# A change to a kernel

A Trainium2 kernel in Tile for eight cores. Each change is traced through the code before it is run; then its result is given, and at the end why.

## The inputs

From the reference program:

~~~python
kernel_name = 'mk_sandwich_d1_jaxref_r8_2ba04a'
~~~

The reference program's inputs, by name, type and shape, before any split over the cores:

~~~text
L0_attn_x: bfloat16 [4, 256, 512]
L0_attn_wq: bfloat16 [512, 512]
L0_attn_wk: bfloat16 [512, 128]
L0_attn_wv: bfloat16 [512, 128]
L0_attn_wo: bfloat16 [512, 512]
L0_ffn_W_base: bfloat16 [512, 512]
L0_ffn_b_base: bfloat16 [512]
L0_ffn_W_gate: bfloat16 [8, 512]
L0_ffn_A: bfloat16 [8, 16, 512]
L0_ffn_B: bfloat16 [8, 512, 16]
~~~

## The kernel

This version passes the check below.

~~~python
import numpy as np
import ml_dtypes
import concourse.bass as bass
from concourse import mybir
from concourse.libnrt import PhysicalAddress, get_dma_mask_from_physical, logical_to_physical_core_id
BF = mybir.dt.bfloat16
F32 = mybir.dt.float32
ALU = mybir.AluOpType
ACT = mybir.ActivationFunctionType
AX = mybir.AxisListType
EPS = 1e-5
NEG = -1e30
P = 128
def input_shard_spec():
    return {"L0_attn_x": (("core_a", "core_b"), None, None)}
def _rope_np():
    freqs = 1.0 / 10000.0 ** (np.arange(0, 16, 2, dtype=np.float32) / 16)
    ang = np.outer(np.arange(256, dtype=np.float32), freqs)
    return np.cos(ang), np.sin(ang)
def _tables():
    cos, sin = _rope_np()
    d = np.arange(P) % 16
    C = cos[:, d // 2].T
    S = sin[:, d // 2].T
    perm = np.zeros((P, 2, 2, P), np.float32)
    for g in range(2):
        for j in range(4):
            for u in range(2):
                for e in range(16):
                    row = 16 * (4 * g + j)
                    col = 32 * j + 16 * u + e
                    perm[row + e, g, 0, col] = 1.0
                    perm[row + (e ^ 1), g, 1, col] = -1.0 if e % 2 == 0 else 1.0
    shared = np.concatenate([C, S, perm.reshape(P, 512)], axis=1)
    sg = np.where(d % 2 == 0, -1.0, 1.0)[:, None]
    per = []
    for h in range(2):
        toks = 2 * np.arange(P) + h
        half = (np.arange(P) % 32) // 16
        csq = np.where(half[:, None] == 0, C[:, toks], sg * S[:, toks])
        key = np.arange(P)[:, None]
        mA = (key <= toks[None, :64]).astype(np.float32)
        mB = (key + 128 <= toks[None, 64:]).astype(np.float32)
        mq = np.where(np.arange(256)[None, :] <= toks[:, None], 0.0, NEG)
        per.append(np.concatenate([csq, mA, mB, mq], axis=1))
    bf = ml_dtypes.bfloat16
    return shared.astype(bf), np.concatenate(per, axis=0).astype(bf)
def kernel(tc, ins, outs):
    nc = tc.nc
    x, out = ins["L0_attn_x"], outs[0]
    sh_np, per_np = _tables()
    sh_d = nc.inline_tensor(sh_np, name="tab_shared")
    per_d = nc.inline_tensor(per_np, name="tab_per")
    with tc.sbuf_pool(name="w", bufs=1) as wp, tc.psum_pool(name="pp", bufs=2) as pp, \
            tc.psum_pool(name="po", bufs=1) as op_, tc.psum_pool(name="pm", bufs=2) as pm, \
            tc.manual_schedule():
        def sb(name, shape, dt=F32):
            return wp.tile(shape, dt, name=name)
        def pair():
            return pp.tile([P, 1024], F32, name="pair")
        def bank():
            return pm.tile([P, 512], F32, name="bank")
        def bankb():
            return bank()[:].bitcast(BF)
        nc.scalar.preload_act_table_set("natural_log_exp_and_others")
        xt = sb("xt", [P, 2, 512], BF)
        wq = sb("wq", [P, 4, 512], BF)
        wqs = ins["L0_attn_wq"][:, :].rearrange("(p k) n -> p k n", k=4)
        wk = sb("wk", [P, 4, 128], BF)
        wv = sb("wv", [P, 4, 128], BF)
        tab = sb("tab", [P, 1024], BF)
        ptab = sb("ptab", [P, 256], BF)
        nc.sync.dma_start(out=xt[:, 0, :], in_=x[0, 0:128, :])
        nc.scalar.dma_start(out=xt[:, 1, :], in_=x[0, 128:256, :])
        nc.sync.dma_start(out=wq[:, 0:2, :], in_=wqs[:, 0:2, :])
        nc.scalar.dma_start(out=wq[:, 2:4, :], in_=wqs[:, 2:4, :])
        nc.scalar.dma_start(out=wk[:], in_=ins["L0_attn_wk"][:, :].rearrange("(p k) n -> p k n", k=4))
        hs = nc.sync.partition_id() % 2
        ha = nc.scalar.partition_id() % 2
        nc.sync.dma_start(out=ptab[:], in_=per_d[bass.ds(hs * 128, 128), 0:256])
        nc.sync.dma_start(out=tab[:], in_=sh_d[:, :])
        perm = tab[:, 512:1024].rearrange("p (g v c) -> p g v c", g=2, v=2)
        csq, mA, mB = ptab[:, 0:128], ptab[:, 128:192], ptab[:, 192:256]
        wo = sb("wo", [P, 4, 512], BF)
        nc.sync.dma_start(out=wo[:], in_=ins["L0_attn_wo"][:, :].rearrange("(c p) n -> p c n", p=P))
        nc.sync.dma_start(out=wv[:], in_=ins["L0_attn_wv"][:, :].rearrange("(p k) n -> p k n", k=4))
        xw = sb("xw", [P, 512], BF)
        nc.sync.dma_start(out=xw[:], in_=x[0].rearrange("(p two) n -> p two n", two=2)[:, bass.ds(hs, 1), :])
        wb = sb("wb", [P, 4, 512], BF)
        nc.sync.dma_start(out=wb[:], in_=ins["L0_ffn_W_base"][:, :].rearrange("(k p) n -> p k n", p=P))
        aa = sb("aa", [P, 512], BF)
        nc.sync.dma_start(out=aa[:], in_=ins["L0_ffn_A"][:, :, :].rearrange("e r d -> (e r) d"))
        wg = sb("wg", [8, 512], BF)
        nc.sync.dma_start(out=wg[:], in_=ins["L0_ffn_W_gate"][:, :])
        bl = sb("bl", [P, 4, 8, 16], BF)
        for k in range(4):
            nc.sync.dma_start(out=bl[:, k, :, :], in_=ins["L0_ffn_B"][:, :, :].rearrange("e (k p) r -> k p e r", p=P)[k])
        bb = sb("bb", [P, 512], BF)
        nc.sync.dma_start(out=bb[:], in_=ins["L0_ffn_b_base"][:].unsqueeze(0).to_broadcast([P, 512]))
        wz = sb("wz", [P, 512], BF)
        nc.vector.memset(wz[:], 0.0)
        epst = sb("epst", [P, 1])
        nc.vector.memset(epst[:], EPS)
        ones = sb("ones", [P, 2], BF)
        nc.vector.memset(ones[:, 0:1], 1.0)
        nc.vector.memset(ones[:, 1:2], -1.0 / 512)
        ev = [sb(f"ev{r}", [P, 512], BF) for r in range(1, 8)]
        for e in ev:
            nc.vector.memset(e[:], 0.0)
        def dummies(n, m=512):
            t = bank()
            for _ in range(n):
                nc.tensor.matmul(t[:, 0:m], lhsT=wz[:, 0:128], rhs=wz[:, 0:m], start=True, stop=True)
        dummies(9)
        ident = sb("ident", [P, P], BF)
        nc.gpsimd.memset(ident[:], 0.0)
        nc.gpsimd.affine_select(out=ident[:], in_=ident[:], compare_op=ALU.not_equal, fill=1.0, base=0, pattern=[[-1, P]], channel_multiplier=1)
        tie = sb("tie", [P, 136], BF)
        nc.gpsimd.iota(tie[:, 128:136], pattern=[[-1, 8]], base=7, channel_multiplier=0, allow_small_or_imprecise_dtypes=True)
        nc.gpsimd.memset(tie[:, 0:128], 0.0)
        nc.gpsimd.tensor_scalar(out=tie[:], in0=tie[:], scalar1=2.0 ** -16, scalar2=0.0, op0=ALU.mult, op1=ALU.add)
        v1 = sb("v1", [P, 2, 8, 17], BF)
        nc.gpsimd.memset(v1[:, :, :, 16:17], 1.0)
        pB = sb("pB", [P, 4, 8, 128], BF)
        nc.gpsimd.memset(pB[:, :, :, 0:64], 0.0)
        with tc.collective(replica_groups=[list(range(8))], shared_outs=[e[:] for e in ev], sems=7) as cc:
            wqr = sb("wqr", [P, 4, 4, 8, 2, 16], BF)
            def qsrc(k):
                return wq[:, k, :].rearrange("p (a r d) -> p r a d", a=8, r=4)
            def plain(eng, k):
                eng.tensor_copy(out=wqr[:, k, :, :, 0, :], in_=qsrc(k))
            def swap(cp, k, b):
                cp(out=wqr[:, k, :, :, 1, :].rearrange("p r a (i b) -> p r a i b", b=2)[:, :, :, :, b],
                   in_=qsrc(k).rearrange("p r a (i b) -> p r a i b", b=2)[:, :, :, :, 1 - b])
            plain(nc.gpsimd, 0)
            plain(nc.gpsimd, 1)
            sc = nc.scalar.copy
            vc = nc.vector.tensor_copy
            mv1 = [sb(f"mv1{t}", [P, 2]) for t in range(2)]
            rs1 = [sb(f"rs1{t}", [P, 1]) for t in range(2)]
            xn = sb("xn", [P, 2, 512], BF)
            xv = xn[:].rearrange("p t (d k) -> p t k d", k=4)
            xnT = sb("xnT", [P, 4, 256], BF)
            xqT = sb("xqT", [P, 4, 128], BF)
            def stats(t):
                st = sb(f"st{t}", [P, 6])
                nc.vector.bn_stats(st[:], xt[:, t, :])
                nc.vector.bn_aggr(mv1[t][:], st[:])
                ln = sb(f"ln1{t}", [P, 1])
                nc.scalar.activation(out=ln[:], in_=mv1[t][:, 1:2], func=ACT.Ln, bias=epst[:], scale=1.0)
                nc.scalar.activation(out=rs1[t][:], in_=ln[:], func=ACT.Exp, scale=-0.5)
            def normx(t):
                nc.vector.tensor_scalar(out=xn[:, t, :], in0=xt[:, t, :], scalar1=mv1[t][:, 0:1], scalar2=rs1[t][:], op0=ALU.subtract, op1=ALU.mult)
            def tr(t):
                psb = bankb()[:, 0:512].rearrange("p (k n) -> p k n", k=4)
                for k in range(4):
                    nc.tensor.transpose(psb[:, k, :], xv[:, t, k, :], ident[:])
                nc.vector.tensor_copy(out=xnT[:, :, 128 * t:128 * (t + 1)], in_=psb)
                nc.scalar.copy(out=xqT[:, :, 64 * t:64 * t + 64].unsqueeze(3), in_=psb.rearrange("p k (i two) -> p k i two", two=2)[:, :, :, bass.ds(ha, 1)])
            stats(0)
            swap(sc, 0, 0)
            stats(1)
            normx(0)
            plain(nc.vector, 2)
            normx(1)
            swap(sc, 0, 1)
            swap(sc, 1, 0)
            tr(0)
            plain(nc.vector, 3)
            swap(sc, 1, 1)
            tr(1)
            dummies(2)
            swap(vc, 3, 0)
            swap(vc, 3, 1)
            swap(sc, 2, 0)
            swap(sc, 2, 1)
            kp = pair()
            for k in range(4):
                nc.tensor.matmul(kp[:, 0:256], lhsT=wk[:, k, :], rhs=xnT[:, k, :], start=(k == 0), stop=(k == 3))
            kCS = sb("kCS", [P, 2, 256], BF)
            nc.vector.tensor_tensor(out=kCS[:], in0=kp[:, 0:256].unsqueeze(1).to_broadcast([P, 2, 256]), in1=tab[:, 0:512].rearrange("p (v n) -> p v n", v=2), op=ALU.mult)
            q32 = sb("q32", [P, 2, 4, 128], BF)
            k32 = sb("k32", [P, 2, 256], BF)
            qp = pair()
            def qproj(g):
                dst = qp[:, 512 * g:512 * g + 512].rearrange("p (r q) -> p r q", r=4)
                for r in range(4):
                    for k in range(4):
                        nc.tensor.matmul(dst[:, r, :], lhsT=wqr[:, k, r, 4 * g:4 * g + 4].rearrange("p j v d -> p (j v d)"), rhs=xqT[:, k, :], start=(k == 0), stop=(k == 3))
                nc.vector.tensor_tensor(out=q32[:, g, :, :], in0=dst, in1=csq.unsqueeze(1).to_broadcast([P, 4, 128]), op=ALU.mult)
            qproj(0)
            for g in range(2):
                o = kp[:, 512 + 256 * g:768 + 256 * g]
                nc.tensor.matmul(o, lhsT=perm[:, g, 0, :], rhs=kCS[:, 0, :], start=True, stop=False)
                nc.tensor.matmul(o, lhsT=perm[:, g, 1, :], rhs=kCS[:, 1, :], start=False, stop=True)
            nc.scalar.copy(out=k32[:], in_=kp[:, 512:1024].rearrange("p (g n) -> p g n", g=2))
            wom = sb("wom", [P, 4])
            for c in (0, 2):
                wj = sb(f"wj{c}", [P, 512], BF)
                nc.vector.tensor_scalar(out=wj[:], in0=wo[:, c, :], scalar1=-1.0 / 512, scalar2=0.0, op0=ALU.mult, op1=ALU.add, accum_out=wom[:, c:c + 1])
            qproj(1)
            po = op_.tile([P, 1024], F32, name="po")
            pog = po[:].rearrange("p (g n) -> p g n", g=2)
            pA = sb("pA", [P, 4, 8, 128], BF)
            on = sb("on", [P, 2, 2, 128], BF)
            oT = sb("oT", [P, 4, 128], BF)
            rda = sb("rda", [P, 2, 2, 8])
            def sA(i, g):
                t = pair()
                for jj in range(2):
                    js = slice(64 * i + 32 * jj, 64 * i + 32 * jj + 32)
                    nc.tensor.matmul(t[:, 512 * jj:512 * jj + 512], lhsT=k32[js, g, 0:128], rhs=q32[js, g, :, :], start=True, stop=True)
                return t
            def sB(i):
                t = pair()
                for g in range(2):
                    for jj in range(2):
                        js = slice(64 * i + 32 * jj, 64 * i + 32 * jj + 32)
                        nc.tensor.matmul(t[:, 512 * jj + 256 * g:512 * jj + 256 * g + 256], lhsT=k32[js, g, 128:256], rhs=q32[js, g, :, 64:128], start=True, stop=True)
                return t
            def eA(i, g, t, jjs=(0, 2)):
                n = jjs[1] - jjs[0]
                dst = pA[:, 2 * i + jjs[0]:2 * i + jjs[1], 4 * g:4 * g + 4, :]
                nc.scalar.activation(out=dst, in_=t[:, 512 * jjs[0]:512 * jjs[1]].rearrange("p (j r q) -> p j r q", q=128, r=4), func=ACT.Exp, scale=0.25)
                sl = dst[:, :, :, 0:64]
                nc.vector.tensor_tensor(out=sl, in0=sl, in1=mA.unsqueeze(1).unsqueeze(1).to_broadcast([P, n, 4, 64]), op=ALU.mult)
            def eB(i, t):
                dst = pB[:, 2 * i:2 * i + 2, :, 64:128].rearrange("p j h q -> p (j h) q")
                nc.scalar.activation(out=dst, in_=t[:].rearrange("p (h q) -> p h q", q=64), func=ACT.Exp, scale=0.25)
                nc.vector.tensor_tensor(out=dst, in0=dst, in1=mB.unsqueeze(1).to_broadcast([P, 16, 64]), op=ALU.mult)
            def av(j, gs=(0, 1)):
                for g in gs:
                    for r in range(4):
                        o = pog[:, g, 17 * (4 * j + r):17 * (4 * j + r) + 17]
                        nc.tensor.matmul(o, lhsT=pA[:, j, 4 * g + r, :], rhs=v1[:, 0, 4 * g + j, :], start=True, stop=False, skip_group_check=True)
                        nc.tensor.matmul(o, lhsT=pB[:, j, 4 * g + r, :], rhs=v1[:, 1, 4 * g + j, :], start=False, stop=True, skip_group_check=True)
            def flip(i, gs=(0, 1)):
                psb = bankb()[:, 0:256].rearrange("p (g q) -> p g q", g=2)
                for g in gs:
                    nc.tensor.transpose(psb[:, g, :], on[:, g, i, :], ident[:])
                sl = slice(gs[0], gs[-1] + 1)
                nc.vector.tensor_copy(out=oT[:].rearrange("p (g i) q -> p g i q", g=2)[:, sl, i, :], in_=psb[:, sl, :])
            def norm(i, gs=(0, 1)):
                sl, n = slice(gs[0], gs[-1] + 1), len(gs)
                src = pog[:, sl, 136 * i:136 * i + 136].rearrange("p g (h e) -> p g h e", e=17)
                rd = rda[:, i, sl, :].unsqueeze(3)
                nc.vector.reciprocal(rd, src[:, :, :, 16:17])
                nc.vector.tensor_tensor(out=on[:, sl, i, :].rearrange("p g (h e) -> p g h e", e=16), in0=src[:, :, :, 0:16], in1=rd.to_broadcast([P, n, 8, 16]), op=ALU.mult)
                flip(i, gs)
            wbc = sb("wbc", [P, 5, 512], BF)
            agT = sb("agT", [P, 4, 136], BF)
            wmu = sb("wmu", [P, 5])
            def wmean():
                t = bank()
                for dc in range(4):
                    for oc in range(4):
                        nc.tensor.matmul(t[:, dc:dc + 1], lhsT=wb[:, oc, 128 * dc:128 * dc + 128], rhs=ones[:, 1:2], start=(oc == 0), stop=(oc == 3))
                for k in range(4):
                    nc.tensor.matmul(t[:, 4:5], lhsT=bl[:, k, :, :].rearrange("p e r -> p (e r)"), rhs=ones[:, 1:2], start=(k == 0), stop=(k == 3))
                nc.vector.tensor_copy(out=wmu[:], in_=t[:, 0:5])
            def wT(dc):
                psb = bankb()[:, 0:512]
                for oc in range(4):
                    src = wb[:, oc, 128 * dc:128 * dc + 128] if dc < 4 else bl[:, oc, :, :].rearrange("p e r -> p (e r)")
                    nc.tensor.transpose(psb[:, 128 * oc:128 * oc + 128], src, ident[:])
                return psb
            def wTe(dc, psb, act=False):
                if act:
                    nc.scalar.activation(out=wbc[:, dc, :], in_=psb, func=ACT.Identity, bias=wmu[:, dc:dc + 1], scale=1.0)
                else:
                    nc.vector.tensor_scalar(out=wbc[:, dc, :], in0=psb, scalar1=wmu[:, dc:dc + 1], scalar2=None, op0=ALU.add)
            def agx():
                psb = bankb()[:, 0:544].rearrange("p (k n) -> p k n", k=4)
                for dc in range(4):
                    nc.tensor.transpose(psb[:, dc, 0:128], aa[:, 128 * dc:128 * dc + 128], ident[:])
                    nc.tensor.transpose(psb[:, dc, 128:136], wg[:, 128 * dc:128 * dc + 128], ident[0:8, 0:8])
                nc.vector.tensor_copy(out=agT[:], in_=psb)
            woc = sb("woc", [P, 4, 512], BF)
            cur, w = wo[:].rearrange("p (a b) n -> p a b n", b=2)[:, :, 1, :], 256
            while w >= 1:
                nxt = sb(f"wos{w}", [P, 2, w])
                nc.gpsimd.tensor_tensor(out=nxt[:], in0=cur[:, :, 0:w], in1=cur[:, :, w:2 * w], op=ALU.add)
                cur, w = nxt, w // 2
            nc.gpsimd.tensor_scalar(out=wom[:].rearrange("p (a b) -> p a b", b=2)[:, :, 1], in0=cur[:, :, 0], scalar1=-1.0 / 512, scalar2=0.0, op0=ALU.mult, op1=ALU.add)
            for c in (0, 2, 1, 3):
                nc.gpsimd.tensor_scalar(out=woc[:, c, :], in0=wo[:, c, :], scalar1=wom[:, c:c + 1], scalar2=1.0, op0=ALU.add, op1=ALU.mult)
            bsum = sb("bsum", [P, 1])
            bc = sb("bc", [P, 512], BF)
            def bias():
                bj = sb("bj", [P, 512], BF)
                nc.vector.tensor_scalar(out=bj[:], in0=bb[:], scalar1=-1.0 / 512, scalar2=0.0, op0=ALU.mult, op1=ALU.add, accum_out=bsum[:])
                nc.gpsimd.tensor_scalar(out=bc[:], in0=bb[:], scalar1=bsum[:], scalar2=1.0, op0=ALU.add, op1=ALU.mult)
            mvo = sb("mvo", [P, 2])
            xc = sb("xc", [P, 512])
            def own():
                sto = sb("sto", [P, 6])
                nc.vector.bn_stats(sto[:], xw[:])
                nc.vector.bn_aggr(mvo[:], sto[:])
                nc.vector.tensor_scalar(out=xc[:], in0=xw[:], scalar1=mvo[:, 0:1], scalar2=None, op0=ALU.subtract)
            def warm(n):
                for _ in range(n):
                    nc.tensor.matmul(po[:, 272:512], lhsT=wz[:, 0:128], rhs=wz[:, 0:240], start=True, stop=True, skip_group_check=True)
            a00 = sA(0, 0)
            vp = bank()
            for c in range(2):
                for k in range(4):
                    nc.tensor.matmul(vp[:, 128 * c:128 * c + 128], lhsT=xnT[:, k, 128 * c:128 * c + 128], rhs=wv[:, k, :], start=(k == 0), stop=(k == 3))
            nc.vector.tensor_copy(out=v1[:, :, :, 0:16], in_=vp[:, 0:256].rearrange("p (c g d) -> p c g d", c=2, d=16))
            a01 = sA(0, 1)
            eA(0, 0, a00)
            b0 = sB(0)
            agx()
            own()
            eA(0, 1, a01)
            warm(4)
            a10 = sA(1, 0)
            eB(0, b0)
            wmean()
            w0 = wT(0)
            b1 = sB(1)
            warm(4)
            av(0)
            av(1)
            eA(1, 0, a10)
            norm(0)
            a11 = sA(1, 1)
            eB(1, b1)
            wTe(0, w0)
            warm(4)
            av(2, (0,))
            av(3, (0,))
            bias()
            eA(1, 1, a11, (0, 1))
            av(2, (1,))
            eA(1, 1, a11, (1, 2))
            norm(1, (0,))
            warm(2)
            av(3, (1,))
            norm(1, (1,))
            flag = sb("flag", [1, 1], mybir.dt.int32)
            def safe_flag():
                a = sb("fl_a", [P, 32])
                src = rda[:].rearrange("p i g h -> p (i g h)")
                nc.gpsimd.tensor_scalar(out=a[:], in0=src, scalar1=2.0 ** -60, scalar2=None, op0=ALU.is_ge)
                b = sb("fl_b", [P, 32])
                nc.gpsimd.tensor_scalar(out=b[:], in0=src, scalar1=2.0 ** 60, scalar2=None, op0=ALU.is_le)
                c = sb("fl_c", [P, 32], BF)
                nc.gpsimd.tensor_tensor(out=c[:], in0=a[:], in1=b[:], op=ALU.mult)
                return c
            def sq_rstd(src, name, scale=1.0, bias=0.0):
                junk = sb(name + "_junk", [P, 512], BF)
                ss = sb(name + "_ss", [P, 1])
                nc.scalar.activation(out=junk[:], in_=src, func=ACT.Square, scale=scale, accum_out=ss[:])
                ln = sb(name + "_l", [P, 1])
                nc.scalar.activation(out=ln[:], in_=ss[:], func=ACT.Ln, bias=epst[:], scale=1.0 / 512)
                rs = sb(name + "_r", [P, 1])
                nc.scalar.activation(out=rs[:], in_=ln[:], func=ACT.Exp, scale=-0.5, bias=bias)
                return ln, rs
            mine = sb("mine", [P, 512], BF)
            def tail(tag, prep):
                big = pair()
                ps, pr = big[:, 0:512], big[:, 512:1024]
                for i, c in enumerate((0, 2, 1, 3)):
                    nc.tensor.matmul(ps, lhsT=oT[:, c, :], rhs=woc[:, c, :], start=(i == 0), stop=(i == 3))
                if prep:
                    w = [wT(1)]
                    wTe(1, w[0])
                    w.append(wT(2))
                    wTe(2, w[1])
                _, r1 = sq_rstd(ps, tag + "n1")
                u = sb(tag + "u", [P, 512], BF)
                nc.vector.scalar_tensor_tensor(out=u[:], in0=ps, scalar=r1[:], in1=xc[:], op0=ALU.mult, op1=ALU.add)
                ph = pair()
                nc.tensor.matmul(ph[:, 0:136], lhsT=ident[:], rhs=tie[:], start=True, stop=False)
                if prep:
                    w.append(wT(3))
                    wTe(3, w[2], act=True)
                ln2, r2 = sq_rstd(u[:], tag + "n2")
                s2 = sb(tag + "s2", [P, 1])
                nc.scalar.activation(out=s2[:], in_=ln2[:], func=ACT.Exp, scale=0.5)
                uT = sb(tag + "uT", [P, 4, 128], BF)
                psb = bankb()[:, 0:512]
                for k in range(4):
                    nc.tensor.transpose(psb[:, 128 * k:128 * k + 128], u[:, 128 * k:128 * k + 128], ident[:])
                nc.vector.tensor_copy(out=uT[:], in_=psb.rearrange("p (k n) -> p k n", k=4))
                x1 = sb(tag + "x1", [P, 512])
                nc.gpsimd.tensor_scalar(out=x1[:], in0=u[:], scalar1=mvo[:, 0:1], scalar2=1.0, op0=ALU.add, op1=ALU.mult)
                b2 = sb(tag + "b2", [P, 1])
                nc.gpsimd.tensor_scalar(out=b2[:], in0=ln2[:], scalar1=-0.5, scalar2=0.0, op0=ALU.mult, op1=ALU.add)
                ds = sb(tag + "ds", [P, 128], BF)
                nc.gpsimd.tensor_scalar(out=ds[:], in0=ident[:], scalar1=s2[:], scalar2=0.0, op0=ALU.mult, op1=ALU.add)
                for k in range(4):
                    nc.tensor.matmul(ph[:, 0:136], lhsT=uT[:, k, :], rhs=agT[:, k, :], start=False, stop=(k == 3))
                if prep:
                    w.append(wT(4))
                lg = ph[:, 128:136]
                m8 = sb(tag + "m8", [P, 8])
                nc.vector.max(m8[:], lg)
                nb = sb(tag + "nb", [P, 1])
                nc.vector.tensor_scalar(out=nb[:], in0=m8[:, 0:1], scalar1=r2[:], scalar2=-1.0, op0=ALU.mult, op1=ALU.mult)
                e8 = sb(tag + "e8", [P, 8])
                nc.scalar.activation(out=e8[:], in_=lg, func=ACT.Exp, scale=r2[:], bias=nb[:])
                if prep:
                    wTe(4, w[3], act=True)
                em = sb(tag + "em", [P, 8])
                es = sb(tag + "es", [P, 1])
                nc.vector.scalar_tensor_tensor(out=em[:], in0=lg, scalar=m8[:, 1:2], in1=e8[:], op0=ALU.is_ge, op1=ALU.mult, accum_out=es[:])
                nc.vector.reciprocal(es[:], es[:])
                hw = sb(tag + "hw", [P, 8, 16], BF)
                nc.vector.scalar_tensor_tensor(out=hw[:], in0=ph[:, 0:128].rearrange("p (e r) -> p e r", e=8), scalar=es[:], in1=em[:].unsqueeze(2).to_broadcast([P, 8, 16]), op0=ALU.mult, op1=ALU.mult)
                for k in range(4):
                    nc.tensor.matmul(pr, lhsT=uT[:, k, :], rhs=wbc[:, k, :], start=(k == 0), stop=False)
                nc.tensor.matmul(pr, lhsT=ds[:], rhs=bc[:], start=False, stop=False)
                psb = bankb()
                nc.tensor.transpose(psb[:, 0:128], hw[:].rearrange("p e r -> p (e r)"), ident[:])
                hT = sb(tag + "hT", [P, 128], BF)
                nc.vector.tensor_copy(out=hT[:], in_=psb[:, 0:128])
                nc.tensor.matmul(pr, lhsT=hT[:], rhs=wbc[:, 4, :], start=False, stop=True)
                if prep:
                    fc = safe_flag()
                    pf = bank()
                    nc.tensor.matmul(pf[0:1, 0:32], lhsT=ones[:, 0:1], rhs=fc[:], start=True, stop=True)
                    with nc.allow_low_precision(reason="counts up to 4096"):
                        nc.vector.tensor_reduce(out=flag[:], in_=pf[0:1, 0:32], op=ALU.add, axis=AX.X)
                _, r3 = sq_rstd(pr, tag + "n3", scale=r2[:], bias=b2[:])
                nc.vector.scalar_tensor_tensor(out=mine[:], in0=pr, scalar=r3[:], in1=x1[:], op0=ALU.mult, op1=ALU.add)
            tail("", True)
            good = nc.values_load(flag[0:1, 0:1], min_val=0, max_val=32 * P)
            with tc.If(good < 32 * P):
                mq = sb("mq", [P, 256], BF)
                nc.sync.dma_start(out=mq[:], in_=per_d[bass.ds(hs * 128, 128), 256:512])
                for i in range(2):
                    for g in range(2):
                        for h8 in range(8):
                            j, r = 2 * i + h8 // 4, h8 % 4
                            js = slice(32 * j, 32 * j + 32)
                            t = bank()
                            nc.tensor.matmul(t[:, 0:256], lhsT=q32[js, g, r, :], rhs=k32[js, g, :], start=True, stop=True)
                            sm = sb("f_sm", [P, 256])
                            nc.vector.tensor_tensor(out=sm[:], in0=t[:, 0:256], in1=mq[:], op=ALU.add)
                            mx = sb("f_mx", [P, 1])
                            nc.vector.tensor_reduce(out=mx[:], in_=sm[:], op=ALU.max, axis=AX.X)
                            nc.vector.tensor_scalar(out=mx[:], in0=mx[:], scalar1=-0.25, scalar2=None, op0=ALU.mult)
                            pq = sb("f_pq", [P, 256], BF)
                            den = sb("f_den", [P, 1])
                            nc.scalar.activation(out=pq[:], in_=sm[:], func=ACT.Exp, scale=0.25, bias=mx[:], accum_out=den[:])
                            psb = bankb()[:, 0:256]
                            for c in range(2):
                                nc.tensor.transpose(psb[:, 128 * c:128 * c + 128], pq[:, 128 * c:128 * c + 128], ident[:])
                            pT = sb("f_pT", [P, 256], BF)
                            nc.vector.tensor_copy(out=pT[:], in_=psb)
                            o = pog[:, g, 16 * h8:16 * h8 + 16]
                            for c in range(2):
                                nc.tensor.matmul(o, lhsT=pT[:, 128 * c:128 * c + 128], rhs=v1[:, c, 4 * g + j, 0:16], start=(c == 0), stop=(c == 1))
                            nc.vector.reciprocal(den[:], den[:])
                            nc.vector.tensor_scalar(out=on[:, g, i, 16 * h8:16 * h8 + 16], in0=o, scalar1=den[:], scalar2=None, op0=ALU.mult)
                    flip(i)
                tail("f_", False)
            ob = out[:, :, :].rearrange("b (p two) f -> b two p f", two=2)
            def store(eng, r, src):
                eng.dma_start(out=ob[r // 2, r % 2], in_=src[:])
            store(nc.sync, 0, mine)
            for arm in tc.SwitchCoreId([mybir.EngineType.Pool], n=256):
                rank = arm.logical % 8
                phys = [logical_to_physical_core_id(arm.logical - rank + r, arm.node_id_4, trn_type="TRN2") for r in range(8)]
                masks = [get_dma_mask_from_physical(q, phys[0]) for q in phys]
                if rank:
                    pa = PhysicalAddress.from_phys(phys[0])
                    cc.remote_dma(ev[rank - 1][:], mine[:], remote_sem=cc.sems[rank - 1], pid=pa.pnc, routing_id=pa.rid, dma_engine_mask=masks[rank])
                else:
                    cc.wait_entry_barrier(synchronizes=[e[:] for e in ev])
                    for r in range(1, 8):
                        cc.wait_inc(cc.sems[r - 1], bin(masks[r]).count("1"), acquire=[ev[r - 1][:]])
        for n, r in enumerate((1, 2, 4, 3, 6, 5, 7)):
            store(nc.scalar if n % 2 == 0 else nc.sync, r, ev[r - 1])
~~~

## The check

Each version is built for the chip and then run in the instruction-level simulator with its race detector on. The run must end, and the outputs must be finite and agree with the reference within bounds. A version can fail by a data race, a semaphore race, a deadlock, NaN or inf, wrong values, a read of memory that it has not written, or a refusal by the build. The simulator fills memory that was never written with NaN and refuses most reads of bytes that still belong to an earlier tile. Tile gives a tile its slot at its first write; tiles of one tag take their slots in the order in which the code first writes them, while other ready work may be reordered; a deadlock over slots is found when the kernel is built.

## Change 1, to the kernel above

~~~diff
--- before.py
+++ after.py
@@ -1,3 +1,4 @@
+from contextlib import ExitStack
 import numpy as np
 import ml_dtypes
 import concourse.bass as bass
@@ -51,13 +52,17 @@
     sh_np, per_np = _tables()
     sh_d = nc.inline_tensor(sh_np, name="tab_shared")
     per_d = nc.inline_tensor(per_np, name="tab_per")
-    with tc.sbuf_pool(name="w", bufs=1) as wp, tc.psum_pool(name="pp", bufs=2) as pp, \
-            tc.psum_pool(name="po", bufs=1) as op_, tc.psum_pool(name="pm", bufs=2) as pm, \
-            tc.manual_schedule():
+    with tc.sbuf_pool(name="w", bufs=1) as wp, tc.psum_pool(name="po", bufs=1) as op_, \
+            tc.psum_pool(name="pm", bufs=2) as pm, ExitStack() as stack, tc.manual_schedule():
+        pools = {}
+        def psum(name, shape):
+            if "now" in pools:
+                pools.pop("now").close()
+            pools["now"] = stack.enter_context(ExitStack())
+            pool = pools["now"].enter_context(tc.psum_pool(name=name, bufs=4 * 512 // shape[1], reuse_waits="tile"))
+            return lambda: pool.tile(shape, F32, name=name)
         def sb(name, shape, dt=F32):
             return wp.tile(shape, dt, name=name)
-        def pair():
-            return pp.tile([P, 1024], F32, name="pair")
         def bank():
             return pm.tile([P, 512], F32, name="bank")
         def bankb():
@@ -132,8 +137,8 @@
             def swap(cp, k, b):
                 cp(out=wqr[:, k, :, :, 1, :].rearrange("p r a (i b) -> p r a i b", b=2)[:, :, :, :, b],
                    in_=qsrc(k).rearrange("p r a (i b) -> p r a i b", b=2)[:, :, :, :, 1 - b])
-            plain(nc.gpsimd, 0)
-            plain(nc.gpsimd, 1)
+            for k in range(4):
+                plain(nc.gpsimd, k)
             sc = nc.scalar.copy
             vc = nc.vector.tensor_copy
             mv1 = [sb(f"mv1{t}", [P, 2]) for t in range(2)]
@@ -157,96 +162,96 @@
                     nc.tensor.transpose(psb[:, k, :], xv[:, t, k, :], ident[:])
                 nc.vector.tensor_copy(out=xnT[:, :, 128 * t:128 * (t + 1)], in_=psb)
                 nc.scalar.copy(out=xqT[:, :, 64 * t:64 * t + 64].unsqueeze(3), in_=psb.rearrange("p k (i two) -> p k i two", two=2)[:, :, :, bass.ds(ha, 1)])
+            early = psum("pe", [P, 512])
             stats(0)
             swap(sc, 0, 0)
             stats(1)
             normx(0)
-            plain(nc.vector, 2)
             normx(1)
             swap(sc, 0, 1)
             swap(sc, 1, 0)
             tr(0)
-            plain(nc.vector, 3)
+            tr(1)
             swap(sc, 1, 1)
-            tr(1)
             dummies(2)
             swap(vc, 3, 0)
             swap(vc, 3, 1)
+            swap(vc, 2, 1)
             swap(sc, 2, 0)
-            swap(sc, 2, 1)
-            kp = pair()
+            kp, kq = early(), early()
             for k in range(4):
                 nc.tensor.matmul(kp[:, 0:256], lhsT=wk[:, k, :], rhs=xnT[:, k, :], start=(k == 0), stop=(k == 3))
             kCS = sb("kCS", [P, 2, 256], BF)
             nc.vector.tensor_tensor(out=kCS[:], in0=kp[:, 0:256].unsqueeze(1).to_broadcast([P, 2, 256]), in1=tab[:, 0:512].rearrange("p (v n) -> p v n", v=2), op=ALU.mult)
             q32 = sb("q32", [P, 2, 4, 128], BF)
-            k32 = sb("k32", [P, 2, 256], BF)
-            qp = pair()
-            def qproj(g):
-                dst = qp[:, 512 * g:512 * g + 512].rearrange("p (r q) -> p r q", r=4)
-                for r in range(4):
+            k32 = [sb(f"k32{g}", [P, 256], BF) for g in range(2)]
+            qp = [early(), early()]
+            def qproj(g, rs):
+                for r in rs:
                     for k in range(4):
-                        nc.tensor.matmul(dst[:, r, :], lhsT=wqr[:, k, r, 4 * g:4 * g + 4].rearrange("p j v d -> p (j v d)"), rhs=xqT[:, k, :], start=(k == 0), stop=(k == 3))
-                nc.vector.tensor_tensor(out=q32[:, g, :, :], in0=dst, in1=csq.unsqueeze(1).to_broadcast([P, 4, 128]), op=ALU.mult)
-            qproj(0)
+                        nc.tensor.matmul(qp[g][:, 128 * r:128 * r + 128], lhsT=wqr[:, k, r, 4 * g:4 * g + 4].rearrange("p j v d -> p (j v d)"), rhs=xqT[:, k, :], start=(k == 0), stop=(k == 3))
+            def qrope(g):
+                nc.vector.tensor_tensor(out=q32[:, g, :, :], in0=qp[g][:].rearrange("p (r q) -> p r q", r=4), in1=csq.unsqueeze(1).to_broadcast([P, 4, 128]), op=ALU.mult)
+            qproj(0, range(4))
+            kq = [kq, bank()]
             for g in range(2):
-                o = kp[:, 512 + 256 * g:768 + 256 * g]
-                nc.tensor.matmul(o, lhsT=perm[:, g, 0, :], rhs=kCS[:, 0, :], start=True, stop=False)
-                nc.tensor.matmul(o, lhsT=perm[:, g, 1, :], rhs=kCS[:, 1, :], start=False, stop=True)
-            nc.scalar.copy(out=k32[:], in_=kp[:, 512:1024].rearrange("p (g n) -> p g n", g=2))
+                nc.tensor.matmul(kq[g][:, 0:256], lhsT=perm[:, g, 0, :], rhs=kCS[:, 0, :], start=True, stop=False)
+                nc.tensor.matmul(kq[g][:, 0:256], lhsT=perm[:, g, 1, :], rhs=kCS[:, 1, :], start=False, stop=True)
+                nc.scalar.copy(out=k32[g][:], in_=kq[g][:, 0:256])
+            qrope(0)
             wom = sb("wom", [P, 4])
-            for c in (0, 2):
+            def womean(c):
                 wj = sb(f"wj{c}", [P, 512], BF)
                 nc.vector.tensor_scalar(out=wj[:], in0=wo[:, c, :], scalar1=-1.0 / 512, scalar2=0.0, op0=ALU.mult, op1=ALU.add, accum_out=wom[:, c:c + 1])
-            qproj(1)
-            po = op_.tile([P, 1024], F32, name="po")
-            pog = po[:].rearrange("p (g n) -> p g n", g=2)
+            womean(0)
+            womean(2)
+            po = [op_.tile([P, 4, 4, 17], F32, name=f"po{g}") for g in range(2)]
             pA = sb("pA", [P, 4, 8, 128], BF)
             on = sb("on", [P, 2, 2, 128], BF)
             oT = sb("oT", [P, 4, 128], BF)
-            rda = sb("rda", [P, 2, 2, 8])
+            rda = sb("rda", [P, 2, 16])
+            def rows(j):
+                return slice(32 * j, 32 * j + 32)
             def sA(i, g):
                 t = pair()
                 for jj in range(2):
-                    js = slice(64 * i + 32 * jj, 64 * i + 32 * jj + 32)
-                    nc.tensor.matmul(t[:, 512 * jj:512 * jj + 512], lhsT=k32[js, g, 0:128], rhs=q32[js, g, :, :], start=True, stop=True)
+                    js = rows(2 * i + jj)
+                    nc.tensor.matmul(t[:, 512 * jj:512 * jj + 512], lhsT=k32[g][js, 0:128], rhs=q32[js, g, :, :], start=True, stop=True)
                 return t
-            def sB(i):
+            def sB(i, g):
                 t = pair()
-                for g in range(2):
-                    for jj in range(2):
-                        js = slice(64 * i + 32 * jj, 64 * i + 32 * jj + 32)
-                        nc.tensor.matmul(t[:, 512 * jj + 256 * g:512 * jj + 256 * g + 256], lhsT=k32[js, g, 128:256], rhs=q32[js, g, :, 64:128], start=True, stop=True)
+                for jj in range(2):
+                    js = rows(2 * i + jj)
+                    nc.tensor.matmul(t[:, 512 * jj:512 * jj + 256], lhsT=k32[g][js, 128:256], rhs=q32[js, g, :, 64:128], start=True, stop=True)
                 return t
-            def eA(i, g, t, jjs=(0, 2)):
-                n = jjs[1] - jjs[0]
-                dst = pA[:, 2 * i + jjs[0]:2 * i + jjs[1], 4 * g:4 * g + 4, :]
-                nc.scalar.activation(out=dst, in_=t[:, 512 * jjs[0]:512 * jjs[1]].rearrange("p (j r q) -> p j r q", q=128, r=4), func=ACT.Exp, scale=0.25)
-                sl = dst[:, :, :, 0:64]
-                nc.vector.tensor_tensor(out=sl, in0=sl, in1=mA.unsqueeze(1).unsqueeze(1).to_broadcast([P, n, 4, 64]), op=ALU.mult)
-            def eB(i, t):
-                dst = pB[:, 2 * i:2 * i + 2, :, 64:128].rearrange("p j h q -> p (j h) q")
-                nc.scalar.activation(out=dst, in_=t[:].rearrange("p (h q) -> p h q", q=64), func=ACT.Exp, scale=0.25)
-                nc.vector.tensor_tensor(out=dst, in0=dst, in1=mB.unsqueeze(1).to_broadcast([P, 16, 64]), op=ALU.mult)
-            def av(j, gs=(0, 1)):
-                for g in gs:
+            def eA(i, g, t):
+                dst = pA[:, 2 * i:2 * i + 2, 4 * g:4 * g + 4, :]
+                nc.scalar.activation(out=dst, in_=t[:].rearrange("p (j r q) -> p j r q", q=128, r=4), func=ACT.Exp, scale=0.25)
+            def mskA(i, g):
+                sl = pA[:, 2 * i:2 * i + 2, 4 * g:4 * g + 4, 0:64]
+                nc.vector.tensor_tensor(out=sl, in0=sl, in1=mA.unsqueeze(1).unsqueeze(1).to_broadcast([P, 2, 4, 64]), op=ALU.mult)
+            def eB(i, g, t):
+                dst = pB[:, 2 * i:2 * i + 2, 4 * g:4 * g + 4, 64:128]
+                nc.scalar.activation(out=dst, in_=t[:].rearrange("p (j n) -> p j n", j=2)[:, :, 0:256].rearrange("p j (r q) -> p j r q", q=64), func=ACT.Exp, scale=0.25)
+            def mskB(i, g):
+                sl = pB[:, 2 * i:2 * i + 2, 4 * g:4 * g + 4, 64:128]
+                nc.vector.tensor_tensor(out=sl, in0=sl, in1=mB.unsqueeze(1).unsqueeze(1).to_broadcast([P, 2, 4, 64]), op=ALU.mult)
+            def av(i, g, src, c):
+                for j in (2 * i, 2 * i + 1):
                     for r in range(4):
-                        o = pog[:, g, 17 * (4 * j + r):17 * (4 * j + r) + 17]
-                        nc.tensor.matmul(o, lhsT=pA[:, j, 4 * g + r, :], rhs=v1[:, 0, 4 * g + j, :], start=True, stop=False, skip_group_check=True)
-                        nc.tensor.matmul(o, lhsT=pB[:, j, 4 * g + r, :], rhs=v1[:, 1, 4 * g + j, :], start=False, stop=True, skip_group_check=True)
-            def flip(i, gs=(0, 1)):
-                psb = bankb()[:, 0:256].rearrange("p (g q) -> p g q", g=2)
-                for g in gs:
-                    nc.tensor.transpose(psb[:, g, :], on[:, g, i, :], ident[:])
-                sl = slice(gs[0], gs[-1] + 1)
-                nc.vector.tensor_copy(out=oT[:].rearrange("p (g i) q -> p g i q", g=2)[:, sl, i, :], in_=psb[:, sl, :])
-            def norm(i, gs=(0, 1)):
-                sl, n = slice(gs[0], gs[-1] + 1), len(gs)
-                src = pog[:, sl, 136 * i:136 * i + 136].rearrange("p g (h e) -> p g h e", e=17)
-                rd = rda[:, i, sl, :].unsqueeze(3)
-                nc.vector.reciprocal(rd, src[:, :, :, 16:17])
-                nc.vector.tensor_tensor(out=on[:, sl, i, :].rearrange("p g (h e) -> p g h e", e=16), in0=src[:, :, :, 0:16], in1=rd.to_broadcast([P, n, 8, 16]), op=ALU.mult)
-                flip(i, gs)
+                        nc.tensor.matmul(po[g][:, j, r, :], lhsT=src[:, j, 4 * g + r, :], rhs=v1[:, c, 4 * g + j, :], start=(c == 0), stop=(c == 1), skip_group_check=True)
+            def flip(g, iis):
+                psb = bankb()[:, 0:256].rearrange("p (i q) -> p i q", i=2)
+                for i in iis:
+                    nc.tensor.transpose(psb[:, i, :], on[:, g, i, :], ident[:])
+                sl = slice(iis[0], iis[-1] + 1)
+                nc.vector.tensor_copy(out=oT[:, 2 * g + iis[0]:2 * g + iis[-1] + 1, :], in_=psb[:, sl, :])
+            def norm(g, iis):
+                lo, hi = iis[0], iis[-1] + 1
+                src = po[g][:, 2 * lo:2 * hi, :, :].rearrange("p j r e -> p (j r) e")
+                rd = rda[:, g, 8 * lo:8 * hi].unsqueeze(2)
+                nc.vector.reciprocal(rd, src[:, :, 16:17])
+                nc.vector.tensor_tensor(out=on[:, g, lo:hi, :].rearrange("p i (h e) -> p (i h) e", e=16), in0=src[:, :, 0:16], in1=rd.to_broadcast([P, 8 * (hi - lo), 16]), op=ALU.mult)
             wbc = sb("wbc", [P, 5, 512], BF)
             agT = sb("agT", [P, 4, 136], BF)
             wmu = sb("wmu", [P, 5])
@@ -258,8 +263,8 @@
                 for k in range(4):
                     nc.tensor.matmul(t[:, 4:5], lhsT=bl[:, k, :, :].rearrange("p e r -> p (e r)"), rhs=ones[:, 1:2], start=(k == 0), stop=(k == 3))
                 nc.vector.tensor_copy(out=wmu[:], in_=t[:, 0:5])
-            def wT(dc):
-                psb = bankb()[:, 0:512]
+            def wT(dc, mk=None):
+                psb = (mk or bank)()[:].bitcast(BF)[:, 0:512]
                 for oc in range(4):
                     src = wb[:, oc, 128 * dc:128 * dc + 128] if dc < 4 else bl[:, oc, :, :].rearrange("p e r -> p (e r)")
                     nc.tensor.transpose(psb[:, 128 * oc:128 * oc + 128], src, ident[:])
@@ -297,50 +302,67 @@
                 nc.vector.bn_stats(sto[:], xw[:])
                 nc.vector.bn_aggr(mvo[:], sto[:])
                 nc.vector.tensor_scalar(out=xc[:], in0=xw[:], scalar1=mvo[:, 0:1], scalar2=None, op0=ALU.subtract)
-            def warm(n):
-                for _ in range(n):
-                    nc.tensor.matmul(po[:, 272:512], lhsT=wz[:, 0:128], rhs=wz[:, 0:240], start=True, stop=True, skip_group_check=True)
+            qproj(1, (0, 1))
+            pair = psum("pp", [P, 1024])
             a00 = sA(0, 0)
+            b00 = sB(0, 0)
+            qproj(1, (2, 3))
+            qrope(1)
             vp = bank()
             for c in range(2):
                 for k in range(4):
                     nc.tensor.matmul(vp[:, 128 * c:128 * c + 128], lhsT=xnT[:, k, 128 * c:128 * c + 128], rhs=wv[:, k, :], start=(k == 0), stop=(k == 3))
+            eA(0, 0, a00)
+            eB(0, 0, b00)
             nc.vector.tensor_copy(out=v1[:, :, :, 0:16], in_=vp[:, 0:256].rearrange("p (c g d) -> p c g d", c=2, d=16))
+            a10 = sA(1, 0)
+            mskA(0, 0)
+            eA(1, 0, a10)
+            dummies(1)
+            b10 = sB(1, 0)
+            mskB(0, 0)
+            eB(1, 0, b10)
+            agx()
+            av(0, 0, pA, 0)
+            av(0, 0, pB, 1)
             a01 = sA(0, 1)
-            eA(0, 0, a00)
-            b0 = sB(0)
-            agx()
+            mskA(1, 0)
+            eA(0, 1, a01)
             own()
-            eA(0, 1, a01)
-            warm(4)
-            a10 = sA(1, 0)
-            eB(0, b0)
+            b01 = sB(0, 1)
+            mskB(1, 0)
+            eB(0, 1, b01)
             wmean()
-            w0 = wT(0)
-            b1 = sB(1)
-            warm(4)
-            av(0)
-            av(1)
-            eA(1, 0, a10)
-            norm(0)
+            dummies(2)
+            av(1, 0, pA, 0)
+            av(1, 0, pB, 1)
             a11 = sA(1, 1)
-            eB(1, b1)
-            wTe(0, w0)
-            warm(4)
-            av(2, (0,))
-            av(3, (0,))
-            bias()
-            eA(1, 1, a11, (0, 1))
-            av(2, (1,))
-            eA(1, 1, a11, (1, 2))
+            norm(0, (0, 1))
+            mskA(0, 1)
+            eA(1, 1, a11)
+            flip(0, (0, 1))
+            b11 = sB(1, 1)
+            mskB(0, 1)
+            eB(1, 1, b11)
+            dummies(2)
+            av(0, 1, pA, 0)
+            av(0, 1, pB, 1)
+            mskA(1, 1)
+            late = psum("pt", [P, 512])
+            w = [wT(0, late), wT(1, late)]
+            wTe(0, w[0], act=True)
+            wTe(1, w[1], act=True)
             norm(1, (0,))
-            warm(2)
-            av(3, (1,))
+            mskB(1, 1)
+            av(1, 1, pA, 0)
+            av(1, 1, pB, 1)
+            flip(1, (0,))
             norm(1, (1,))
+            flip(1, (1,))
             flag = sb("flag", [1, 1], mybir.dt.int32)
             def safe_flag():
                 a = sb("fl_a", [P, 32])
-                src = rda[:].rearrange("p i g h -> p (i g h)")
+                src = rda[:].rearrange("p g h -> p (g h)")
                 nc.gpsimd.tensor_scalar(out=a[:], in0=src, scalar1=2.0 ** -60, scalar2=None, op0=ALU.is_ge)
                 b = sb("fl_b", [P, 32])
                 nc.gpsimd.tensor_scalar(out=b[:], in0=src, scalar1=2.0 ** 60, scalar2=None, op0=ALU.is_le)
@@ -358,41 +380,51 @@
                 return ln, rs
             mine = sb("mine", [P, 512], BF)
             def tail(tag, prep):
-                big = pair()
-                ps, pr = big[:, 0:512], big[:, 512:1024]
-                for i, c in enumerate((0, 2, 1, 3)):
-                    nc.tensor.matmul(ps, lhsT=oT[:, c, :], rhs=woc[:, c, :], start=(i == 0), stop=(i == 3))
+                ps, pr = late(), bank()
+                ps, pr = ps[:], pr[:]
+                for c in range(4):
+                    nc.tensor.matmul(ps, lhsT=oT[:, c, :], rhs=woc[:, c, :], start=(c == 0), stop=(c == 3))
                 if prep:
-                    w = [wT(1)]
-                    wTe(1, w[0])
-                    w.append(wT(2))
-                    wTe(2, w[1])
+                    w.append(wT(2, late))
+                    wTe(2, w[2])
+                    w.append(wT(3, late))
+                    wTe(3, w[3])
+                    bias()
+                    dummies(4)
                 _, r1 = sq_rstd(ps, tag + "n1")
                 u = sb(tag + "u", [P, 512], BF)
-                nc.vector.scalar_tensor_tensor(out=u[:], in0=ps, scalar=r1[:], in1=xc[:], op0=ALU.mult, op1=ALU.add)
-                ph = pair()
+                uT = sb(tag + "uT", [P, 4, 128], BF)
+                for i in range(2):
+                    sl = slice(256 * i, 256 * i + 256)
+                    nc.vector.scalar_tensor_tensor(out=u[:, sl], in0=ps[:, sl], scalar=r1[:], in1=xc[:, sl], op0=ALU.mult, op1=ALU.add)
+                ph = late()
                 nc.tensor.matmul(ph[:, 0:136], lhsT=ident[:], rhs=tie[:], start=True, stop=False)
-                if prep:
-                    w.append(wT(3))
-                    wTe(3, w[2], act=True)
-                ln2, r2 = sq_rstd(u[:], tag + "n2")
+                sa, sb_ = sb(tag + "sa", [P, 1]), sb(tag + "sb", [P, 1])
+                junk = sb(tag + "junk", [P, 512], BF)
+                nc.scalar.activation(out=junk[:, 0:256], in_=u[:, 0:256], func=ACT.Square, accum_out=sa[:])
+                nc.gpsimd.tensor_scalar(out=sa[:], in0=sa[:], scalar1=1.0 / 512, scalar2=EPS, op0=ALU.mult, op1=ALU.add)
+                nc.scalar.activation(out=junk[:, 256:512], in_=u[:, 256:512], func=ACT.Square, accum_out=sb_[:])
+                ln2 = sb(tag + "ln2", [P, 1])
+                r2 = sb(tag + "r2", [P, 1])
                 s2 = sb(tag + "s2", [P, 1])
+                nc.scalar.activation(out=ln2[:], in_=sb_[:], func=ACT.Ln, bias=sa[:], scale=1.0 / 512)
+                nc.scalar.activation(out=r2[:], in_=ln2[:], func=ACT.Exp, scale=-0.5)
                 nc.scalar.activation(out=s2[:], in_=ln2[:], func=ACT.Exp, scale=0.5)
-                uT = sb(tag + "uT", [P, 4, 128], BF)
-                psb = bankb()[:, 0:512]
-                for k in range(4):
-                    nc.tensor.transpose(psb[:, 128 * k:128 * k + 128], u[:, 128 * k:128 * k + 128], ident[:])
-                nc.vector.tensor_copy(out=uT[:], in_=psb.rearrange("p (k n) -> p k n", k=4))
-                x1 = sb(tag + "x1", [P, 512])
-                nc.gpsimd.tensor_scalar(out=x1[:], in0=u[:], scalar1=mvo[:, 0:1], scalar2=1.0, op0=ALU.add, op1=ALU.mult)
+                for i in range(2):
+                    psb = late()[:].bitcast(BF)[:, 0:256]
+                    for k in range(2):
+                        nc.tensor.transpose(psb[:, 128 * k:128 * k + 128], u[:, 256 * i + 128 * k:256 * i + 128 * k + 128], ident[:])
+                    nc.vector.tensor_copy(out=uT[:, 2 * i:2 * i + 2, :], in_=psb.rearrange("p (k n) -> p k n", k=2))
                 b2 = sb(tag + "b2", [P, 1])
                 nc.gpsimd.tensor_scalar(out=b2[:], in0=ln2[:], scalar1=-0.5, scalar2=0.0, op0=ALU.mult, op1=ALU.add)
                 ds = sb(tag + "ds", [P, 128], BF)
                 nc.gpsimd.tensor_scalar(out=ds[:], in0=ident[:], scalar1=s2[:], scalar2=0.0, op0=ALU.mult, op1=ALU.add)
+                x1 = sb(tag + "x1", [P, 512])
+                nc.gpsimd.tensor_scalar(out=x1[:], in0=u[:], scalar1=mvo[:, 0:1], scalar2=1.0, op0=ALU.add, op1=ALU.mult)
                 for k in range(4):
                     nc.tensor.matmul(ph[:, 0:136], lhsT=uT[:, k, :], rhs=agT[:, k, :], start=False, stop=(k == 3))
                 if prep:
-                    w.append(wT(4))
+                    w.append(wT(4, late))
                 lg = ph[:, 128:136]
                 m8 = sb(tag + "m8", [P, 8])
                 nc.vector.max(m8[:], lg)
@@ -401,7 +433,7 @@
                 e8 = sb(tag + "e8", [P, 8])
                 nc.scalar.activation(out=e8[:], in_=lg, func=ACT.Exp, scale=r2[:], bias=nb[:])
                 if prep:
-                    wTe(4, w[3], act=True)
+                    wTe(4, w[4], act=True)
                 em = sb(tag + "em", [P, 8])
                 es = sb(tag + "es", [P, 1])
                 nc.vector.scalar_tensor_tensor(out=em[:], in0=lg, scalar=m8[:, 1:2], in1=e8[:], op0=ALU.is_ge, op1=ALU.mult, accum_out=es[:])
@@ -429,13 +461,13 @@
             with tc.If(good < 32 * P):
                 mq = sb("mq", [P, 256], BF)
                 nc.sync.dma_start(out=mq[:], in_=per_d[bass.ds(hs * 128, 128), 256:512])
-                for i in range(2):
-                    for g in range(2):
+                for g in range(2):
+                    for i in range(2):
                         for h8 in range(8):
                             j, r = 2 * i + h8 // 4, h8 % 4
                             js = slice(32 * j, 32 * j + 32)
                             t = bank()
-                            nc.tensor.matmul(t[:, 0:256], lhsT=q32[js, g, r, :], rhs=k32[js, g, :], start=True, stop=True)
+                            nc.tensor.matmul(t[:, 0:256], lhsT=q32[js, g, r, :], rhs=k32[g][js, :], start=True, stop=True)
                             sm = sb("f_sm", [P, 256])
                             nc.vector.tensor_tensor(out=sm[:], in0=t[:, 0:256], in1=mq[:], op=ALU.add)
                             mx = sb("f_mx", [P, 1])
@@ -449,12 +481,12 @@
                                 nc.tensor.transpose(psb[:, 128 * c:128 * c + 128], pq[:, 128 * c:128 * c + 128], ident[:])
                             pT = sb("f_pT", [P, 256], BF)
                             nc.vector.tensor_copy(out=pT[:], in_=psb)
-                            o = pog[:, g, 16 * h8:16 * h8 + 16]
+                            o = po[g][:, j, r, 0:16]
                             for c in range(2):
                                 nc.tensor.matmul(o, lhsT=pT[:, 128 * c:128 * c + 128], rhs=v1[:, c, 4 * g + j, 0:16], start=(c == 0), stop=(c == 1))
                             nc.vector.reciprocal(den[:], den[:])
                             nc.vector.tensor_scalar(out=on[:, g, i, 16 * h8:16 * h8 + 16], in0=o, scalar1=den[:], scalar2=None, op0=ALU.mult)
-                    flip(i)
+                    flip(g, (0, 1))
                 tail("f_", False)
             ob = out[:, :, :].rearrange("b (p two) f -> b two p f", two=2)
             def store(eng, r, src):
~~~

### Trace

1. The diff in order.
 - Pools: `pp` becomes a chain of PSUM pools made by `psum()`, each closing the one before. `pe` has 4 one-bank slots, `pp` has 2 two-bank slots, `pt` has 4 one-bank slots, all with `reuse_waits="tile"`.
 - `plain` moves to gpsimd for all k, and the swaps are shuffled.
 - `kp`, `kq` and `qp[0..1]` are single banks of `pe`. `kq[1]` is a `bank()`. `k32` is split by g.
 - `po` becomes two tiles `[P,4,4,17]`. `rda` becomes `[P,2,16]`.
 - `sB`, `eA`, `eB`, `mskA` and `mskB` work per (i,g). `av` is split by source `c`.
 - `flip` and `norm` are indexed by g. `wT` takes a pool.
 - The main sequence is reordered, with `qproj(1, ...)` in two parts around the pool change.
 - `tail` uses `late()` and `bank()`, and u's statistics come in halves.
 - The fallback's loops swap, and it writes `po[g][:, j, r, 0:16]`.

2. PSUM space. `po0` and `po1` take one bank each: 4·4·17·4 = 1088 bytes, padded to 2 KiB. `pm` has 2 banks, and the chained pool has 4·2 KiB or 2·4 KiB, so 4 banks. The sum is 8 of 8. It fits only because `pe`, `pp` and `pt` occupy the same four banks.

3. Swaps and plain copies. `plain` covers k = 0..3. The swaps cover k=0 and k=1 on scalar for both b, k=2 with b=1 on vector and b=0 on scalar, and k=3 on vector for both b. Every `wqr` byte has a writer before `qproj(0, range(4))`. This closes.

4. Slots of `pe`, by first write: `kp` (K projection), `qp[0]` (`qproj(0, ...)`), `kq[0]` (perm matmul), then `qp[1]` (`qproj(1, (0, 1))`). That is four tiles in four banks, so `qp[1]` occupies the fourth. `qproj(1, (0, 1))` fills its columns 0:256.

5. The pool change. `pair = psum("pp", [P, 1024])` runs `pools.pop("now").close()` while `qp[1]` is half written. Its other accesses follow: `qproj(1, (2, 3))` writes columns 256:512, and `qrope(1)` reads all 512. Between the close and these stand `a00 = sA(0, 0)` and `b00 = sB(0, 0)`. The question is whether the two pair slots avoid `qp[1]`. They cannot: two slots of two banks cover all four banks. With slots taken in order, `a00` covers `kp` and `qp[0]`, and `b00` covers `kq[0]` and `qp[1]`.

6. What `a00` waits for. The last reader of `kp` is the kCS product, and that of `qp[0]` is `qrope(0)`. Both precede it on Vector and depend on earlier work only. `a00` proceeds.

7. What `b00` waits for. A tile's release depends on all its accessors, so that of `qp[1]` comes after `qrope(1)`. `qrope(1)` needs `qproj(1, (2, 3))`, whose matmuls come after `b00`'s on TensorE. The Trainium skill's TensorE page has MATMULs start and complete in program order, with only LDWEIGHTS pulled ahead. If the TensorE stream keeps code order, `b00`'s first matmul waits on a release that needs later matmuls of its own queue: a cycle.

8. Could the scheduler place `qproj(1, (2, 3))` ahead of `b00`? Ready work may be reordered in general, and those matmuls write an already placed tile. Here the body is under `tc.manual_schedule()`, whose name says that the written order is the schedule. Its definition is not printed. With code order kept, the cycle stands, and the build looks for slot deadlocks. With reordering allowed, the kernel runs on to step 9.

9. `av`. For (i=0, g=0), the call with `pA, 0` issues eight matmuls with `start=True` into eight 17-column ranges of one bank, and all span 128 partitions. Then `pB, 1` issues eight with `start=False`. The Trainium skill's PSUM page says that a `first_mm` matmul clears the written bits of the whole 2 KiB bank on the quadrants written. After the eighth start only (j=1, r=3) has bits set. The other seven `pB` matmuls therefore overwrite the `pA` sums. In the old code each start was followed at once by its own accumulating partner, so no group was cut.

10. Consequence of step 9. `pB[:, :, :, 0:64]` is memset to 0, so for query rows 0..63 the overwritten sums and denominators are 0. `nc.vector.reciprocal` of 0 gives inf, and 0·inf gives NaN in `on`. `safe_flag` tests `rda` against 2^60, finds inf, and so `good < 32 * P` holds. The fallback recomputes `on` one head at a time and calls `tail("f_", False)`, which rewrites `mine`. The stored output could thus be repaired, but inf and NaN have already appeared on the way.

11. Other pair tiles. `a10` waits on `eA(0, 0)` and `b10` on `eB(0, 0)`, both written before. The order a00, b00, a10, b10, a01, b01, a11, b11 alternates the two slots, and each reader is issued before the next user. No second cycle appears here.

12. Pool `pt`. `late = psum("pt", ...)` follows the reads of `a11` and `b11`. Its first writes are w0, w1, ps, w2, w3, ph. w3 can reuse w0's slot after `wTe(0, ...)`, and ph can reuse w1's. The two transpose banks and `wT(4, late)` then have released slots from w2, ps or w3. This closes.

13. Pool `pm`. `pr` is first written after the `dummies(4)` tile and is held to the end of the tail. The hw transpose and `pf` share the other slot, `pf` after the copy into `hT`. This closes.

14. Operand checks. `sB`'s two row tiles go to different banks (columns 0 and 512), and so do `sA`'s. GpSimd's new operands (`sa`, `wqr`) are in SBUF. `ln2` uses `bias=sa[:]`, which already holds sum/512 + EPS, and a scale of 1/512 on the other half, so the variance is whole. `oT` index 2g+i matches `woc`'s chunks. These close.

15. Weighing. Two faults stand: the wait of `b00` on `qp[1]`, which needs TensorE work placed behind `b00`, and the written bits cleared between the halves of `av`. The first is met when the kernel is built, before any data exist, provided that `manual_schedule` keeps code order. The second would follow as inf and NaN if the schedule could slip `qproj(1, (2, 3))` forward. The forecast is a deadlock over the reused banks, with inf or NaN as the next likeliest result.

Verdict before the run: it deadlocks (chance of passing: 5 in 100).

### Result

The version deadlocked.

~~~text
concourse.bass_interp.DeadlockException: Deadlock detected!
Core 0, ins I-329, BassTilePoolBoundary (release boundary of pool pe) from kernel.py::60 deadlocked waiting for instruction I-347, InstTensorTensor from kernel.py::194 to complete in instruction I-329
Core 0, ins I-329, BassTilePoolBoundary (release boundary of pool pe) from kernel.py::60 deadlocked waiting for instruction I-344, InstMatmult from kernel.py::192 to complete in instruction I-329
Core 0, ins I-329, BassTilePoolBoundary (release boundary of pool pe) from kernel.py::60 deadlocked waiting for instruction I-341, InstMatmult from kernel.py::192 to complete in instruction I-329
Core 0, ins I-329, BassTilePoolBoundary (release boundary of pool pe) from kernels/tile_own_5c48b751
~~~

## Trying a fix

Steps 5 and 7 found it: the boundary I-329, made by `pools.pop("now").close()` (line 60), waits for `qrope(1)` (I-347, line 194) and `qproj` matmuls I-344 and I-341 (line 192), all later; the fourth line is cut. `qp[1]` must leave `pe`. Step 9's starts need mending too.

~~~diff
--- before.py
+++ after.py
@@ -186,5 +186,5 @@
             q32 = sb("q32", [P, 2, 4, 128], BF)
             k32 = [sb(f"k32{g}", [P, 256], BF) for g in range(2)]
-            qp = [early(), early()]
+            qp = [early(), bank()]
             def qproj(g, rs):
                 for r in rs:
@@ -240,5 +240,5 @@
                 for j in (2 * i, 2 * i + 1):
                     for r in range(4):
-                        nc.tensor.matmul(po[g][:, j, r, :], lhsT=src[:, j, 4 * g + r, :], rhs=v1[:, c, 4 * g + j, :], start=(c == 0), stop=(c == 1), skip_group_check=True)
+                        nc.tensor.matmul(po[g][:, j, r, :], lhsT=src[:, j, 4 * g + r, :], rhs=v1[:, c, 4 * g + j, :], start=(c == 0 and j == 0 and r == 0), stop=(c == 1), skip_group_check=True)
             def flip(g, iis):
                 psb = bankb()[:, 0:256].rearrange("p (i q) -> p i q", i=2)
~~~

Every access to `pe` now precedes its close, and `qproj(1, ...)` stays split around the scores. In the two `pm` banks, `qp[1]` sits beside `kq[1]`; `vp` follows once `k32[1]` is copied, and PSUM stays at eight banks. One start per `po` bank leaves the other ranges' bits clear, so `pA` overwrites and `pB` adds. The risks are those start=False first writes and a later fault that the deadlock hid. Chance of passing: 80 in 100.

The patched version passed the check.

The run confirms that the patched version builds and passes the check; it was not run on a chip. The patch cures both faults and keeps the pool chain and the split `qproj(1, ...)`. It gives up the fourth `pe` slot, left unused while `qp[1]` and `kq[1]` share `pm`, so `vp` waits for a slot there; `kq[1]` could go into `pe` instead. The `start` hunk was not tested alone, so its need is not proven by a run.

## Why change 1 failed

The deciding rule comes from the message: a closed pool's release boundary waits for every accessor of its tiles, even one written after the close. Before the change `pp` stayed open to the end of its `with` block, so no close could fall between two accesses. The second rule is the Trainium skill's on PSUM: a start clears the written bits of its whole bank on the quadrants written. Formerly each start's accumulating partner followed at once.

On a chip. The build stops while the instructions are being ordered, so no program exists and nothing reaches a chip.

The trace in hindsight. The forecast of a deadlock was right. Steps 4 and 5 decided it, with step 7's rule that a release follows all accessors.

Step 7 puts the wait at `b00`: "`b00`'s first matmul waits on a release". The printed lines name only the release boundary, which is written before both `a00` and `b00`, as a waiter; they do not contradict step 7. Step 15 repeats step 7 with "the wait of `b00` on `qp[1]`". Step 6's "`a00` proceeds" is not contradicted either: the printed lines name nothing that waits on the boundary.

Step 8 rested on an unprinted definition of `manual_schedule`; the result settles that no reordering rescued the build.

Steps 9 and 10, the cut accumulations (seven for each of the four (i, g) pairs), were not run. Their arithmetic holds by the PSUM page. The patched version lacks that fault: `start=(c == 0 and j == 0 and r == 0)` clears each `po[g]` bank once, and later groups overwrite where the bits are clear.

To carry over. When a change closes one tile pool to open another midway, list every access to each tile of the closed pool and check that all are written before the close, including the second half of a split producer and its reader.
